# A change to a kernel

A Trainium2 kernel in Tile for eight cores. Each change is traced through the code before it is run; then its result is given, and at the end why.

## The inputs

From the reference program:

~~~python
kernel_name = 'mk_decoder_preln_d1_seqx_r4_7b2e3e'
~~~

The reference program's inputs, by name, type and shape, before any split over the cores:

~~~text
x: bfloat16 [4, 512, 512]
ctx_512: bfloat16 [4, 1601, 128]
L0_attn_wq: bfloat16 [512, 512]
L0_attn_bq: bfloat16 [512]
L0_attn_wk: bfloat16 [512, 512]
L0_attn_bk: bfloat16 [512]
L0_attn_wv: bfloat16 [512, 512]
L0_attn_bv: bfloat16 [512]
L0_attn_wo: bfloat16 [512, 512]
L0_attn_bo: bfloat16 [512]
L0_xattn_Wq: bfloat16 [512, 512]
L0_xattn_Wkv_expand: bfloat16 [1024, 128]
L0_xattn_Wout: bfloat16 [512, 512]
L0_ffn_proj1: bfloat16 [2048, 512]
L0_ffn_proj1_bias: bfloat16 [2048]
L0_ffn_proj2: bfloat16 [512, 2048]
L0_ffn_proj2_bias: bfloat16 [512]
L0_ffn_gate_w: bfloat16 [512, 8]
~~~

## The kernel

This version passes the check below.

~~~python
from contextlib import ExitStack
import concourse.bass as bass
from concourse import mybir
from concourse.libnrt import PhysicalAddress
from concourse.replica_groups import get_dma_mask_from_physical, logical_to_physical_core_id
BF = mybir.dt.bfloat16
F32 = mybir.dt.float32
I32 = mybir.dt.int32
AF = mybir.ActivationFunctionType
ALU = mybir.AluOpType
AX = mybir.AxisListType
ET = mybir.EngineType
P = 128
H = 16
SCALE = 1.0 / (32.0 ** 0.5)
EPS = 1e-5
RZ_LO, RZ_HI = 1e-28, 1e28
NEG = -3e38
F, L = 1, 0
CHIP = [list(range(8))]
def input_shard_spec():
    return {
        "x": (("core_a", "core_b"), None, None),
        "ctx_512": (("core_a", "core_b"), None, None),
    }
def kernel(tc, ins, outs):
    nc = tc.nc
    out = outs[0]
    x, ctx = ins["x"], ins["ctx_512"]
    with ExitStack() as es:
        wp = es.enter_context(tc.tile_pool(name="w", bufs=1))
        sb = es.enter_context(tc.tile_pool(name="sb", bufs=2))
        attn_scope = es.enter_context(ExitStack())
        ap = attn_scope.enter_context(tc.tile_pool(name="ap", bufs=1))
        early_scope = es.enter_context(ExitStack())
        wa = early_scope.enter_context(tc.tile_pool(name="wa", bufs=1))
        ps_s = es.enter_context(tc.tile_pool(name="ps_s", bufs=3, space=bass.MemoryType.PSUM))
        ps_p = es.enter_context(tc.tile_pool(name="ps_p", bufs=2, space=bass.MemoryType.PSUM))
        def pp(shape=(P, 512), dt=F32):
            return ps_p.tile(list(shape), dt, name="pp")
        def ss(shape=(P, 2, 512), dt=F32):
            return ps_s.tile(list(shape), dt, name="ss")
        xv = x[0].rearrange("(t i p) d -> i t p d", p=2, t=2)
        xin = [wa.tile([P, 2, 512], BF, name=f"xin{t}") for t in range(2)]
        for t in (F, L):
            nc.sync.dma_start(out=xin[t][:, 0, :], in_=xv[:, t, 0])
            nc.scalar.dma_start(out=xin[t][:, 1, :], in_=xv[:, t, 1])
        def wT(pool, name, src, rows, cols):
            t = pool.tile([P, cols // P, rows], BF, name=name)
            nc.sync.dma_start_transpose(out=t[:], in_=src)
            return t
        def colbias16(name, src, n):
            b16 = wp.tile([P, n // P], BF, name=name)
            with nc.allow_non_contiguous_dma(reason="small bias"):
                nc.sync.dma_start(out=b16[:], in_=src.rearrange("(m p) -> p m", p=P))
            return b16
        def rowbias(name, src, n=512):
            b16 = wp.tile([P, n], BF, name=name)
            nc.sync.dma_start(out=b16[:], in_=src.unsqueeze(0).to_broadcast([P, n]))
            return b16
        ctxT = wT(wp, "ctxT", ctx[0, 0:512, :], 512, 128)
        wkvT = wT(wp, "wkvT", ins["L0_xattn_Wkv_expand"][:, :], 1024, 128)
        pid_s = nc.sync.partition_id()
        lo_s = nc.sync.snap((pid_s % 2) * 256)
        hi_s = nc.sync.snap(((pid_s + 1) % 2) * 256)
        mine_s, theirs_s = bass.ds(lo_s, 256), bass.ds(hi_s, 256)
        wkT = wT(wa, "wkT", ins["L0_attn_wk"][mine_s, :], 256, 512)
        wqT = wT(wa, "wqT", ins["L0_attn_wq"][mine_s, :], 256, 512)
        bq = colbias16("bq", ins["L0_attn_bq"][mine_s], 256)
        wvT = wT(wa, "wvT", ins["L0_attn_wv"][mine_s, :], 256, 512)
        bv = rowbias("bv", ins["L0_attn_bv"][mine_s], 256)
        bo = rowbias("bo", ins["L0_attn_bo"][:])
        woT = wp.tile([P, 4, 512], BF, name="woT")
        for i, half in enumerate((mine_s, theirs_s)):
            nc.sync.dma_start_transpose(out=woT[:, 2 * i:2 * i + 2, :], in_=ins["L0_attn_wo"][:, half])
        w2qT = wT(wp, "w2qT", ins["L0_xattn_Wq"][:, :], 512, 512)
        p1b16 = colbias16("p1b16", ins["L0_ffn_proj1_bias"][:], 2048)
        p2b = rowbias("p2b", ins["L0_ffn_proj2_bias"][:])
        def late_loads():
            return (wT(wp, "w2oT", ins["L0_xattn_Wout"][:, :], 512, 512),
                    wT(wp, "p1T", ins["L0_ffn_proj1"][:, :], 2048, 512),
                    wT(wp, "p2T", ins["L0_ffn_proj2"][:, :], 512, 2048))
        pid_v = nc.vector.partition_id()
        par_v, par_v1 = nc.vector.snap(pid_v % 2), nc.vector.snap((pid_v + 1) % 2)
        par_g = nc.gpsimd.snap(nc.gpsimd.partition_id() % 2)
        onesf = wp.tile([P, P], F32, name="onesf")
        nc.vector.memset(onesf[:], 1.0)
        mhalf = wp.tile([P, 1], F32, name="mhalf")
        nc.vector.memset(mhalf[:], -0.5)
        warm = wp.tile([P, 1], F32, name="warm")
        nc.scalar.activation(warm[:], onesf[:, 0:1], AF.Exp)
        ident = wp.tile([P, P], BF, name="ident")
        nc.gpsimd.affine_select(out=ident[:], in_=onesf[:], pattern=[[-1, P]], base=0, channel_multiplier=1,
                                compare_op=ALU.is_equal, fill=0.0)
        vaug = wp.tile([P, 4, H // 2, 33], BF, name="vaug")
        v2aug = wp.tile([P, 4, H, 33], BF, name="v2aug")
        nc.vector.memset(vaug[:, :, :, 32:33], 1.0)
        nc.vector.memset(v2aug[:, :, :, 32:33], 1.0)
        onesb = wp.tile([P, 1], BF, name="onesb")
        nc.vector.memset(onesb[:], 1.0)
        zero = wp.tile([P, 512], BF, name="zero")
        nc.gpsimd.memset(zero[:], 0.0)
        junk = pp()
        masks = wp.tile([P, 2, 64], BF, name="masks")
        rzs = wp.tile([P, 64], F32, name="rzs")
        for p_ in range(2):
            nc.gpsimd.affine_select(out=masks[:, p_, :], in_=onesf[:, 0:64], pattern=[[2, 64]], base=p_,
                                    channel_multiplier=-1, compare_op=ALU.is_ge, fill=0.0)
        m2 = wp.tile([P, 2, 64], BF, name="m2")
        for a in range(2):
            nc.gpsimd.tensor_copy(m2[:, a, :], masks[:, bass.ds(par_g, 1), :].rearrange("p o f -> p (o f)"))
        def ln_stats(src, tag, bufs=2):
            st = sb.tile([P, 6], F32, name="st" + tag, bufs=bufs)
            nc.vector.bn_stats(out=st[:], in_=src)
            mv = sb.tile([P, 2], F32, name="mv" + tag, bufs=bufs)
            nc.vector.bn_aggr(out=mv[:], in_=st[:])
            ve = sb.tile([P, 1], F32, name="ve" + tag, bufs=bufs)
            nc.vector.tensor_scalar(ve[:], mv[:, 1:2], EPS, None, op0=ALU.add)
            rs = sb.tile([P, 1], F32, name="rs" + tag, bufs=bufs)
            nc.gpsimd.tensor_tensor(rs[:], ve[:], mhalf[:], op=ALU.pow)
            return mv, rs
        def keep_warm(ps, n):
            for _ in range(n):
                nc.tensor.matmul(ps, zero[:, 0:P], zero[:], start=True, stop=True, skip_group_check=True)
        def ln_first(srcs_):
            mk = lambda shape, dt, nm: [sb.tile(shape, dt, name=nm, bufs=4) for _ in range(4)]
            st, mv = mk([P, 6], F32, "sta"), mk([P, 2], F32, "mva")
            ve, rs, nb = mk([P, 1], F32, "vea"), mk([P, 1], F32, "rsa"), mk([P, 1], F32, "nba")
            h = mk([P, 512], BF, "ha")
            def aggr(ii):
                for i in ii:
                    nc.vector.bn_aggr(out=mv[i][:], in_=st[i][:])
                for i in ii:
                    nc.vector.tensor_scalar(ve[i][:], mv[i][:, 1:2], EPS, None, op0=ALU.add)
                    nc.gpsimd.tensor_tensor(rs[i][:], ve[i][:], mhalf[:], op=ALU.pow)
            def scale_act(i):
                nc.vector.tensor_scalar(nb[i][:], mv[i][:, 0:1], rs[i][:], -1.0, op0=ALU.mult, op1=ALU.mult)
                nc.scalar.activation(h[i][:], srcs_[i], AF.Identity, bias=nb[i][:], scale=rs[i][:])
            nc.vector.bn_stats(out=st[0][:], in_=srcs_[0])
            nc.vector.bn_stats(out=st[1][:], in_=srcs_[1])
            aggr((0, 1))
            nc.vector.bn_stats(out=st[2][:], in_=srcs_[2])
            scale_act(0)
            nc.vector.bn_stats(out=st[3][:], in_=srcs_[3])
            scale_act(1)
            aggr((2, 3))
            for i in (2, 3):
                nc.vector.tensor_scalar(h[i][:], srcs_[i], mv[i][:, 0:1], rs[i][:], op0=ALU.subtract, op1=ALU.mult)
            return h, rs
        def ln_apply(src, stats, tag, bufs=2):
            mv, rs = stats
            h = sb.tile([P, 512], BF, name="h" + tag, bufs=bufs)
            nc.vector.tensor_scalar(h[:], src, mv[:, 0:1], rs[:], op0=ALU.subtract, op1=ALU.mult)
            return h
        def h_transpose(h, dstT, evac):
            pt = pp((P, 4, P), BF)
            for k in range(4):
                nc.tensor.transpose(pt[:, k, :], h[:, k * P:(k + 1) * P], ident[:])
            if evac is None:
                return lambda: nc.vector.tensor_copy(dstT, pt[:])
            if evac == "act":
                nc.scalar.copy(dstT, pt[:])
            else:
                nc.vector.tensor_copy(dstT, pt[:])
        def ln(src, tag):
            return ln_apply(src, ln_stats(src, tag), tag)
        hAB = [wp.tile([P, 2, 4, P], BF, name=f"hAB{t}") for t in range(2)]
        kT = wp.tile([P, 2, 512], BF, name="kT")
        k2T = wp.tile([P, 4, 512], BF, name="k2T")
        qT = [wp.tile([P, 2, 2, P], BF, name=f"qT{t}") for t in range(2)]
        ob = [wp.tile([P, 256], BF, name=f"ob{t}") for t in range(2)]
        sendx = [wp.tile([P, 264], BF, name=f"sendx{t}") for t in range(2)]
        recvx = [wp.tile([P, 264], BF, name=f"recvx{t}") for t in range(2)]
        rzp = wp.tile([P, 2, 8], F32, name="rzp")
        q2T = [wp.tile([P, 4, P], BF, name=f"q2T{t}") for t in range(2)]
        xown = [wp.tile([P, 512], BF, name=f"xown{t}") for t in range(2)]
        x2 = [wp.tile([P, 512], F32, name=f"x2_{t}") for t in range(2)]
        x2hl = [wp.tile([P, 2, 512], BF, name=f"x2hl{t}") for t in range(2)]
        x3b = [wp.tile([P, 512], F32, name=f"x3b{t}") for t in range(2)]
        gT = [wp.tile([P, 16, P], BF, name=f"gT{t}") for t in range(2)]
        p1b = wp.tile([P, 16], F32, name="p1b")
        pieces = [(F, 0, 512), (L, 0, 256), (L, 256, 256)]
        mine = [wp.tile([P, n], BF, name=f"mine{i}") for i, (t, c0, n) in enumerate(pieces)]
        every = [wp.tile([P, 8, n], BF, name=f"every{i}") for i, (t, c0, n) in enumerate(pieces)]
        def hj(j):
            return hAB[j // 2][:, j % 2]
        def bcol(b):
            return b[:].unsqueeze(2).to_broadcast([P, 4, P])
        def proj_T(w, rhs, dst, bias, evac="dve", big=False, warm=0):
            ps = ss((P, 4, P)) if big else pp((P, 4, P))
            keep_warm(ps[:].rearrange("p a b -> p (a b)"), warm)
            for m in range(4):
                for k in range(4):
                    nc.tensor.matmul(ps[:, m, :], w[:, k, m * P:(m + 1) * P], rhs[:, k, :], start=k == 0, stop=k == 3)
            if bias is not None:
                nc.vector.tensor_tensor(dst, ps[:], bcol(bias), op=ALU.add)
            elif evac == "act":
                nc.scalar.copy(dst, ps[:])
            else:
                nc.vector.tensor_copy(dst, ps[:])
        def proj_k_half(ps, g, t):
            for k in range(4):
                nc.tensor.matmul(ps[:, 2 * t:2 * t + 2, :], wkT[:, k, g * P:(g + 1) * P], hAB[t][:, :, k, :],
                                 start=k == 0, stop=k == 3, skip_group_check=True)
        def proj_k_out(ps, g):
            src = ps[:].rearrange("p j q -> p (j q)")
            if g == 0:
                nc.scalar.copy(kT[:, g, :], src)
            else:
                nc.vector.tensor_copy(kT[:, g, :], src)
        def proj_q(t, g):
            ps = pp((P, 2 * P))
            for k in range(4):
                nc.tensor.matmul(ps[:], wqT[:, k, g * P:(g + 1) * P], hAB[t][:, :, k, :], start=k == 0, stop=k == 3)
            def evac():
                for p_, slot in enumerate((par_v, par_v1)):
                    dst = qT[t][:, g, bass.ds(slot, 1), :].rearrange("p o q -> p (o q)")
                    nc.vector.tensor_scalar(dst, ps[:, p_ * P:(p_ + 1) * P], bqf[:, g:g + 1], None, op0=ALU.add)
            return evac
        def proj_v(j):
            ps = pp((P, 256))
            for k in range(4):
                nc.tensor.matmul(ps[:], hj(j)[:, k, :], wvT[:, k, :], start=k == 0, stop=k == 3)
            return lambda: nc.vector.tensor_tensor(vaug[:, j, :, 0:32], ps[:].rearrange("p (h d) -> p h d", d=32),
                                                   bv[:].rearrange("p (h d) -> p h d", d=32), op=ALU.add)
        def k2(m):
            ps = pp()
            nc.tensor.matmul(ps[:], wkvT[:, 0, m * P:(m + 1) * P], ctxT[:, 0, :], start=True, stop=True)
            return lambda: nc.vector.tensor_copy(k2T[:, m, :], ps[:])
        def k2_pair(a):
            ps = ss()
            for i in range(2):
                m = 2 * a + i
                nc.tensor.matmul(ps[:, i, :], wkvT[:, 0, m * P:(m + 1) * P], ctxT[:, 0, :], start=True, stop=True)
            return lambda: nc.scalar.copy(k2T[:, 2 * a:2 * a + 2, :], ps[:])
        def v2_pair(a):
            ps = ss()
            for i in range(2):
                t = 2 * a + i
                nc.tensor.matmul(ps[:, i, :], ctxT[:, 0, t * P:(t + 1) * P], wkvT[:, 0, 512:1024], start=True, stop=True)
            return lambda: nc.scalar.copy(v2aug[:, 2 * a:2 * a + 2, :, 0:32], ps[:].rearrange("p t (h d) -> p t h d", d=32))
        def v2(t, copy=nc.vector.tensor_copy):
            ps = pp()
            nc.tensor.matmul(ps[:], ctxT[:, 0, t * P:(t + 1) * P], wkvT[:, 0, 512:1024], start=True, stop=True)
            return lambda: copy(v2aug[:, t, :, 0:32], ps[:].rearrange("p (h d) -> p h d", d=32))
        SELF = [(j, 0, j * P, P) for j in range(4)]
        CROSS = [[(1, 64, 0, 64), (0, 0, 64, P)],
                 [(3, 64, 0, 64), (2, 0, 64, P), (0, 0, 192, P), (1, 0, 320, P)]]
        PVORD = [[1, 0], [3, 2, 0, 1]]
        def scores(g, qT_, kT_, blocks, dst, off):
            tiles = [ss(), ss()]
            width = blocks[-1][2] + blocks[-1][3]
            for (j, q0, c0, w) in blocks:
                for h in range(4):
                    nc.tensor.matmul(tiles[h // 2][:, h % 2, c0:c0 + w], kT_[32 * h:32 * h + 32, g, j * P:(j + 1) * P],
                                     qT_[32 * h:32 * h + 32, g, q0:q0 + w], start=True, stop=True, skip_group_check=True)
            for a in range(2):
                nc.scalar.activation(dst[:, 2 * a:2 * a + 2, off:off + width], tiles[a][:, :, 0:width], AF.Exp, scale=SCALE)
        def s_self(t, sl, g):
            pT = ap.tile([P, 4, 512], BF, name="pT", bufs=8)
            scores(g, qT[t][:, :, sl, :], kT, SELF, pT, 0)
            return pT
        def s_cross(t, g):
            dst = pT2[t][g]
            scores(g, q2T[t], k2T, CROSS[t], dst, 64)
            return dst
        def mask(t, *gs):
            for g in gs:
                dst = pT2[t][g]
                mb = m2[:].rearrange("p a f -> p (a f)").unsqueeze(1).to_broadcast([P, 4, P])
                nc.vector.tensor_tensor(dst[:, :, 64:192], dst[:, :, 64:192], mb, op=ALU.mult)
        def pv_mm(gs, pts, v_, order, warm=0):
            bank = pp()
            keep_warm(bank[:], warm)
            ps = bank[:, 0:132 * len(gs)].rearrange("p (h d) -> p h d", d=33)
            n = len(order)
            for gi, g in enumerate(gs):
                for h in range(4):
                    for i, j in enumerate(order):
                        nc.tensor.matmul(ps[:, 4 * gi + h, :], pts[gi][:, h, i * P:(i + 1) * P],
                                         v_[:, j, 4 * g + h, :], start=i == 0, stop=i == n - 1)
            return ps
        def pv_out(ps, rz, dst):
            nc.vector.reciprocal(rz, ps[:, :, 32])
            nc.vector.tensor_tensor(dst.rearrange("p (h d) -> p h d", d=32), ps[:, :, 0:32],
                                    rz.unsqueeze(2).to_broadcast([P, ps.shape[1], 32]), op=ALU.mult)
        def o_transpose(chunks):
            pt = pp((P, 4, P), BF)
            for k in range(4):
                nc.tensor.transpose(pt[:, k, :], chunks[k], ident[:])
            oT = sb.tile([P, 4, P], BF, name="oT")
            return oT, lambda: nc.vector.tensor_copy(oT[:], pt[:])
        def chunks_of(*tiles):
            return [tl[:, k * P:(k + 1) * P] for tl in tiles for k in range(4 // len(tiles))]
        def o_proj(oT, w, res, dst, warm=0):
            ps = pp()
            keep_warm(ps[:], warm)
            for k in range(4):
                nc.tensor.matmul(ps[:], oT[:, k, :], w[:, k, :], start=k == 0, stop=k == 3)
            nc.vector.tensor_tensor(dst[:], ps[:], res[:], op=ALU.add)
        def x2_split(t):
            nc.gpsimd.tensor_copy(x2hl[t][:, 0, :], x2[t][:])
            nc.gpsimd.tensor_tensor(x2hl[t][:, 1, :], x2[t][:], x2hl[t][:, 0, :], op=ALU.subtract)
        def o2_res(t, warm=0):
            ps = pp()
            keep_warm(ps[:], warm)
            for i in range(2):
                nc.tensor.matmul(ps[:], ident[:], x2hl[t][:, i, :], start=i == 0, stop=False)
            return ps
        def x3_out(t, ps):
            nc.vector.tensor_copy(x3[t][:], ps[:])
        def res_mm(t, big):
            ps = ss((P, 512)) if big else pp()
            nc.tensor.matmul(ps[:], ident[:], xown[t][:], start=True, stop=False)
            nc.tensor.matmul(ps[:], ident[:], bo[:], start=False, stop=False)
            return ps
        def o_mm(ps, oT, w, between=None):
            for k in range(4):
                if k == 2 and between is not None:
                    between()
                nc.tensor.matmul(ps[:], oT[:, k, :], w[:, k, :], start=False, stop=k == 3)
        def ffn_up(t, h3T_, q0, q1, ps0=None):
            for quad in range(q0, q1):
                ps = ps0 if ps0 is not None else ss((P, 4, P))
                for mm in range(4):
                    m = 4 * quad + mm
                    for k in range(4):
                        nc.tensor.matmul(ps[:, mm, :], p1T[:, k, m * P:(m + 1) * P], h3T_[:, k, :], start=k == 0, stop=k == 3)
                for mm in range(4):
                    m = 4 * quad + mm
                    nc.scalar.activation(gT[t][:, m, :], ps[:, mm, :], AF.Gelu, bias=p1b[:, m:m + 1])
        def ffn_down(t, c0, n, between=None):
            ps = ss((P, n))
            for k in range(16):
                if k == 12 and between is not None:
                    between()
                nc.tensor.matmul(ps[:], gT[t][:, k, :], p2T[:, k, c0:c0 + n], start=k == 0, stop=k == 15)
            return ps
        bqf = wp.tile([P, 2], F32, name="bqf")
        S4 = [0, 1, 2, 3]
        with tc.manual_schedule(engines={ET.PE, ET.DVE, ET.Activation, ET.Pool}):
            for i in range(12):
                nc.tensor.matmul(junk[:], zero[:, 0:P], zero[:], start=True, stop=True)
            TOK = [2 * F, 2 * F + 1, 2 * L, 2 * L + 1]
            srcs = [xin[j // 2][:, j % 2, :] for j in TOK]
            hs, rs = ln_first(srcs)
            for r in recvx:
                nc.gpsimd.tensor_copy(r[:, 0:1], rs[3][:])
            k2_out = []
            for i, (j, evac) in enumerate(zip(TOK, ("act", "act", "act", "dve"))):
                h_transpose(hs[i], hj(j), evac)
                if i < 2:
                    k2_out.append(k2_pair(i))
            nc.vector.tensor_copy(bqf[:], bq[:])
            for e in k2_out:
                e()
        ob2 = [sb.tile([P, 512], BF, name="ob2") for _ in range(2)]
        h2T = [sb.tile([P, 4, P], BF, name="h2T") for _ in range(2)]
        h3T = [sb.tile([P, 4, P], BF, name="h3T") for _ in range(2)]
        x3 = [sb.tile([P, 512], F32, name="x3") for _ in range(2)]
        pTs, c = {}, {}
        def S(t, sl, g):
            pTs[t, sl, g] = s_self(t, sl, g)
        def S2(t, g):
            c[t, g] = s_cross(t, g)
        def pv1(t, sl):
            ps = pv_mm((0, 1), [pTs[t, sl, g] for g in (0, 1)], vaug, S4)
            def evac():
                if sl:
                    pv_out(ps, rzp[:, t, :], sendx[t][:, 0:256])
                    nc.vector.tensor_copy(sendx[t][:, 256:264], rzp[:, t, :])
                else:
                    pv_out(ps, rzs[:, 8 * t:8 * t + 8], ob[t][:])
            return evac
        def pv2(t, *gs, warm=0):
            ps = pv_mm(gs, [c[t, g] for g in gs], v2aug, PVORD[t], warm)
            z, n = 16 + 16 * t + 4 * gs[0], 4 * len(gs)
            return lambda: pv_out(ps, rzs[:, z:z + n], ob2[t][:, 128 * gs[0]:128 * gs[0] + 32 * n])
        def q2_half(t, a):
            ps = pp((P, 2, P))
            for i in range(2):
                m = 2 * a + i
                for k in range(4):
                    nc.tensor.matmul(ps[:, i, :], w2qT[:, k, m * P:(m + 1) * P], h2T[t][:, k, :], start=k == 0, stop=k == 3)
            return lambda: nc.vector.tensor_copy(q2T[t][:, 2 * a:2 * a + 2, :], ps[:])
        def x2_out(t, r):
            nc.vector.tensor_copy(x2[t][:], r[:])
        MANUAL = {ET.PE, ET.DVE, ET.Activation, ET.Pool}
        def to_partner(cc, t):
            for arm in tc.SwitchCoreId([ET.Pool], n=512):
                node = arm.node_id_4
                rank = arm.logical % 8
                peer = logical_to_physical_core_id(arm.logical - rank + (rank ^ 1), node)
                me = int(arm) % 128
                pa = PhysicalAddress.from_phys(peer, node_id=node)
                cc.remote_dma(recvx[t][:], sendx[t][:], remote_sem=cc.sems[t], pid=pa.pnc, routing_id=pa.rid,
                              dma_engine_mask=get_dma_mask_from_physical(me, peer))
                cc.wait_inc(cc.sems[t], bin(get_dma_mask_from_physical(peer, me)).count("1"), acquire=[recvx[t][:]])
        with tc.collective(replica_groups=CHIP, alternate_barrier_sems=True, shared_outs=[r[:] for r in recvx], sems=2) as cc:
            with tc.manual_schedule(engines=MANUAL):
                psk = [ss((P, 4, P)) for _ in range(2)]
                proj_k_half(psk[0], 0, F)
                proj_k_half(psk[0], 0, L)
                proj_k_out(psk[0], 0)
                e = proj_q(F, 0)
                e()
                proj_k_half(psk[1], 1, F)
                proj_k_half(psk[1], 1, L)
                S(F, 1, 0)
                f = proj_q(F, 1)
                proj_k_out(psk[1], 1)
                f()
                e = proj_v(0)
                e()
                S(F, 1, 1)
                e = proj_v(1)
                e()
                e = proj_v(2)
                e()
                e = proj_v(3)
                e()
                S(F, 0, 0)
                e = proj_q(L, 0)
                e()
                e = proj_q(L, 1)
                e()
                S(F, 0, 1)
                e = pv1(F, 1)
                e()
            to_partner(cc, F)
            with tc.manual_schedule(engines=MANUAL):
                nc.gpsimd.tensor_copy(p1b[:], p1b16[:])
                for t in (F, L):
                    nc.gpsimd.tensor_copy(xown[t][:], xin[t][:, bass.ds(par_g, 1), :].rearrange("p o d -> p (o d)"))
                early_scope.close()
                cross_scope = es.enter_context(ExitStack())
                ac = cross_scope.enter_context(tc.tile_pool(name="ac", bufs=1))
                pT2 = [[ac.tile([P, 4, 256 * (t + 1)], BF, name=f"pT2_{t}_{g}") for g in range(4)] for t in range(2)]
                for t in (F, L):
                    for g in range(4):
                        nc.gpsimd.memset(pT2[t][g][:, :, 0:64], 0.0)
                S(L, 1, 0)
                e = v2(0)
                f = pv1(F, 0)
                e()
                f()
                S(L, 1, 1)
                oT, e = o_transpose(chunks_of(ob[F], recvx[F]))
                rF = res_mm(F, False)
                e()
                o_mm(rF, oT, woT, between=lambda: S(L, 0, 0))
                st = ln_stats(rF[:], "b")
                x2_out(F, rF)
                f = pv1(L, 1)
                S(L, 0, 1)
                hF = ln_apply(x2[F][:], st, "b")
                f()
                v2b = v2_pair(1)
            to_partner(cc, L)
        w2oT, p1T, p2T = late_loads()
        with tc.manual_schedule(engines=MANUAL):
            f = h_transpose(hF, h2T[F][:], None)
            f()
            x2_split(F)
            e = q2_half(F, 0)
            v2b()
            f = pv1(L, 0)
            e()
            f()
            S2(F, 0)
            e = q2_half(F, 1)
            oT, f = o_transpose(chunks_of(ob[L], recvx[L]))
            e()
            f()
            rL = res_mm(L, False)
            S2(F, 1)
            o_mm(rL, oT, woT)
            S2(F, 2)
            mask(F, 0)
            st = ln_stats(rL[:], "b")
            x2_out(L, rL)
            hL = ln_apply(x2[L][:], st, "b")
            x2_split(L)
            e = v2(1)
            S2(F, 3)
            e()
            f = h_transpose(hL, h2T[L][:], None)
            f()
            g = pv2(F, 0)
            mask(F, 1)
            e = q2_half(L, 0)
            g()
            e()
            g = pv2(F, 1)
            S2(L, 0)
            g()
            mask(F, 2)
            f = q2_half(L, 1)
            f()
            mask(F, 3)
            g = pv2(F, 2)
            S2(L, 1)
            g()
            g = pv2(F, 3)
            g()
            S2(L, 2)
            mask(L, 0)
            ps = o2_res(F)
            oT, e = o_transpose(chunks_of(ob2[F]))
            e()
            S2(L, 3)
            for k in range(4):
                nc.tensor.matmul(ps[:], oT[:, k, :], w2oT[:, k, :], start=False, stop=k == 3)
            mask(L, 1)
            mask(L, 2)
            mask(L, 3)
            st = ln_stats(ps[:], "c")
            x3_out(F, ps)
            h = ln_apply(x3[F][:], st, "c")
            nc.gpsimd.tensor_tensor(x3b[F][:], x3[F][:], p2b[:], op=ALU.add)
            up0 = ss((P, 4, P))
            keep_warm(up0[:].rearrange("p a b -> p (a b)"), 3)
            e = pv2(L, 0, 1)
            f = h_transpose(h, h3T[F][:], None)
            f()
            e()
            nc.scalar.preload_act_table(AF.Gelu)
            keep_warm(up0[:].rearrange("p a b -> p (a b)"), 1)
            ffn_up(F, h3T[F], 0, 1, up0)
            e = pv2(L, 2, 3)
            e()
            ffn_up(F, h3T[F], 1, 2)
            oT, e = o_transpose(chunks_of(ob2[L]))
            e()
            ffn_up(F, h3T[F], 2, 3)
            ps = o2_res(L)
            for k in range(4):
                nc.tensor.matmul(ps[:], oT[:, k, :], w2oT[:, k, :], start=False, stop=k == 3)
            st = ln_stats(ps[:], "c")
            x3_out(L, ps)
            ffn_up(F, h3T[F], 3, 4)
            h = ln_apply(x3[L][:], st, "c")
            nc.gpsimd.tensor_tensor(x3b[L][:], x3[L][:], p2b[:], op=ALU.add)
            nc.gpsimd.tensor_copy(every[0][:, 0, 0:1], x3b[L][:, 0:1])
            psA = ffn_down(F, 0, 512, between=lambda: h_transpose(h, h3T[L][:], "dve"))
            nc.vector.tensor_tensor(mine[0][:], psA[:], x3b[F][:], op=ALU.add)
            ffn_up(L, h3T[L], 0, 2)
            for t in range(2):
                nc.vector.tensor_copy(rzs[:, 48 + 8 * t:56 + 8 * t], recvx[t][:, 256:264])
            okt = wp.tile([P, 64], F32, name="okt")
            nc.vector.tensor_scalar(okt[:], rzs[:], RZ_LO, None, op0=ALU.is_gt)
            nc.vector.scalar_tensor_tensor(okt[:], rzs[:], RZ_HI, okt[:], op0=ALU.is_lt, op1=ALU.mult)
            okm = wp.tile([P, 1], BF, name="okm")
            nc.vector.tensor_reduce(okm[:], okt[:], axis=AX.X, op=ALU.min)
            fl = pp((P, 1))
            flag = wp.tile([1, 1], I32, name="flag")
            nc.tensor.matmul(fl[0:1, :], okm[:], onesb[:], start=True, stop=True)
            nc.vector.tensor_scalar(flag[:], fl[0:1, :], 127.5, None, op0=ALU.is_lt)
            ffn_up(L, h3T[L], 2, 4)
            psBC = [ffn_down(L, 0, 256), ffn_down(L, 256, 256)]
        cross_scope.close()
        attn_scope.close()
        bad = nc.values_load(flag[0:1, 0:1], min_val=0, max_val=1)
        scope = dict(locals())
        with tc.If(bad > 0, preferred_fallthrough_block=False):
            with tc.tile_pool(name="fb", bufs=1) as fb:
                exact_attention(nc, fb, scope)
        ov = out[:, :, :].rearrange("b (t i p) d -> t i b p d", p=2, t=2)
        with tc.collective(replica_groups=CHIP, alternate_barrier_sems=True, shared_outs=[e[:] for e in every], sems=len(pieces)) as cc:
            for i in (1, 2):
                c0 = pieces[i][1]
                nc.vector.tensor_tensor(mine[i][:], psBC[i - 1][:], x3b[L][:, c0:c0 + 256], op=ALU.add)
            for arm in tc.SwitchCoreId([ET.Pool, ET.SP], n=512):
                node = arm.node_id_4
                rank = arm.logical % 8
                base = arm.logical - rank
                root = logical_to_physical_core_id(base, node)
                if rank:
                    pa = PhysicalAddress.from_phys(root, node_id=node)
                    mask = get_dma_mask_from_physical(int(arm) % 128, root)
                    for i in range(len(pieces)):
                        cc.remote_dma(every[i][:, rank, :], mine[i][:], remote_sem=cc.sems[i], pid=pa.pnc,
                                      routing_id=pa.rid, dma_engine_mask=mask)
                else:
                    total = sum(
                        bin(get_dma_mask_from_physical(logical_to_physical_core_id(base + r, node), root)).count("1")
                        for r in range(1, 8))
                    cc.wait_entry_barrier(synchronizes=[e[:] for e in every])
                    for i, (t, c0, n) in enumerate(pieces):
                        nc.gpsimd.tensor_copy(every[i][:, 0, :], mine[i][:])
                        cc.wait_inc(cc.sems[i], total, acquire=[every[i][:]])
                        ev = every[i][:].rearrange("i (b p) d -> i b p d", p=2)
                        if n == 512:
                            nc.sync.dma_start(out=ov[t], in_=ev)
                        else:
                            for p_ in range(2):
                                nc.sync.dma_start(out=ov[t, :, :, p_, c0:c0 + n], in_=ev[:, :, p_, :])
def exact_attention(nc, fb, v):
    pp, ss = v["pp"], v["ss"]
    ident, par_v = v["ident"], v["par_v"]
    def o_T(ob):
        obf = ob[:].rearrange("p g h d -> p (g h d)")
        oT, e = v["o_transpose"](v["chunks_of"](obf))
        e()
        return oT
    def attention(t, qT_, kT_, v_, tmap, negm, ob):
        for hd in range(H):
            g, r = hd // 4, 32 * (hd % 4)
            s = ss((P, 512))
            nc.tensor.matmul(s[:], qT_[r:r + 32, g, :], kT_[r:r + 32, g, :], start=True, stop=True)
            src = s[:]
            if negm is not None:
                sm = fb.tile([P, 512], F32, name="fsm")
                nc.vector.tensor_tensor(sm[:], src, negm, op=ALU.add)
                src = sm[:]
            mx = fb.tile([P, 1], F32, name="fmx")
            nc.vector.tensor_reduce(mx[:], src, axis=AX.X, op=ALU.max)
            nm = fb.tile([P, 1], F32, name="fnm")
            nc.vector.tensor_scalar(nm[:], mx[:], -SCALE, None, op0=ALU.mult)
            pn = fb.tile([P, 512], BF, name="fpn")
            nc.scalar.activation(pn[:], src, AF.Exp, scale=SCALE, bias=nm[:])
            pt = ss((P, 4, P), BF)
            for k in range(4):
                nc.tensor.transpose(pt[:, k, :], pn[:, k * P:(k + 1) * P], ident[:])
            pT = fb.tile([P, 4, P], BF, name="fpT")
            nc.vector.tensor_copy(pT[:], pt[:])
            o = pp((P, 33))
            for j in range(4):
                nc.tensor.matmul(o[:], pT[:, j, :], v_[:, tmap[j], hd, :], start=j == 0, stop=j == 3)
            rz = fb.tile([P, 1], F32, name="frz")
            nc.vector.reciprocal(rz[:], o[:, 32:33])
            nc.vector.tensor_scalar(ob[:, g, hd % 4, :], o[:, 0:32], rz[:], None, op0=ALU.mult)
    ins, hAB = v["ins"], v["hAB"]
    def full_T(name):
        nat = fb.tile([P, 4, 512], BF, name="fnat")
        nc.sync.dma_start(out=nat[:], in_=ins[name][:, :].rearrange("(m p) d -> p m d", p=P))
        w = fb.tile([P, 4, 512], BF, name="f" + name)
        for k in range(4):
            pt = pp((P, 4, P), BF)
            for m in range(4):
                nc.tensor.transpose(pt[:, m, :], nat[:, m, k * P:(k + 1) * P], ident[:])
            nc.vector.tensor_copy(w[:, k, :], pt[:].rearrange("p m q -> p (m q)"))
        return w
    def column(name):
        b16 = fb.tile([P, 4], BF, name="f" + name)
        with nc.allow_non_contiguous_dma(reason="small bias"):
            nc.sync.dma_start(out=b16[:], in_=ins[name][:].rearrange("(m p) -> p m", p=P))
        return b16[:].unsqueeze(2)
    wq, wk, wv, wo = (full_T(f"L0_attn_w{c}") for c in "qkvo")
    bq, bk = column("L0_attn_bq"), column("L0_attn_bk")
    bv = fb.tile([P, 512], BF, name="fbv")
    nc.sync.dma_start(out=bv[:], in_=ins["L0_attn_bv"][:].unsqueeze(0).to_broadcast([P, 512]))
    kTb = fb.tile([P, 4, 512], BF, name="kTb")
    vaug = fb.tile([P, 4, H, 33], BF, name="fvaug")
    nc.vector.memset(vaug[:, :, :, 32:33], 1.0)
    for m in range(4):
        ps = pp()
        for t in range(2):
            for k in range(4):
                nc.tensor.matmul(ps[:, 256 * t:256 * t + 256], wk[:, k, m * P:(m + 1) * P], hAB[t][:, :, k, :],
                                 start=k == 0, stop=k == 3, skip_group_check=True)
        nc.vector.tensor_tensor(kTb[:, m, :], ps[:], bk[:, m, :].to_broadcast([P, 512]), op=ALU.add)
        ps = pp()
        for k in range(4):
            nc.tensor.matmul(ps[:], hAB[m // 2][:, m % 2, k, :], wv[:, k, :], start=k == 0, stop=k == 3)
        nc.vector.tensor_tensor(vaug[:, m, :, 0:32], ps[:].rearrange("p (h d) -> p h d", d=32),
                                bv[:].rearrange("p (h d) -> p h d", d=32), op=ALU.add)
    for t in (F, L):
        hown = fb.tile([P, 4, P], BF, name="fhown")
        nc.vector.tensor_copy(hown[:], hAB[t][:, bass.ds(par_v, 1)].rearrange("p o k q -> p (o k) q"))
        qTf = fb.tile([P, 4, P], BF, name="fqT")
        ps = pp((P, 4, P))
        for m in range(4):
            for k in range(4):
                nc.tensor.matmul(ps[:, m, :], wq[:, k, m * P:(m + 1) * P], hown[:, k, :], start=k == 0, stop=k == 3)
        nc.vector.tensor_tensor(qTf[:], ps[:], bq.to_broadcast([P, 4, P]), op=ALU.add)
        negs = fb.tile([P, 2, 512], BF, name="fnegs")
        for p_ in range(2):
            nc.gpsimd.affine_select(out=negs[:, p_, :], in_=v["zero"][:], pattern=[[-1, 512]], base=256 * t + p_,
                                    channel_multiplier=2, compare_op=ALU.is_ge, fill=NEG)
        negm = fb.tile([P, 512], BF, name="fnegm")
        nc.vector.tensor_copy(negm[:], negs[:, bass.ds(par_v, 1), :].rearrange("p o f -> p (o f)"))
        ob = fb.tile([P, 4, 4, 32], BF, name="fob")
        attention(t, qTf, kTb, vaug, [0, 1, 2, 3], None, ob)
        r = v["res_mm"](t, False)
        v["o_mm"](r, o_T(ob), wo)
        h = v["ln"](r[:], "b")
        v["x2_out"](t, r)
        h2T = fb.tile([P, 4, P], BF, name="fh2T")
        v["h_transpose"](h, h2T[:], "dve")
        v["proj_T"](v["w2qT"], h2T, v["q2T"][t][:], None)
        ob = fb.tile([P, 4, 4, 32], BF, name="fob")
        attention(t, v["q2T"][t], v["k2T"], v["v2aug"], [0, 1, 2, 3], negm[:], ob)
        x3 = fb.tile([P, 512], F32, name="x3")
        v["o_proj"](o_T(ob), v["w2oT"], v["x2"][t], x3)
        h3T = fb.tile([P, 4, P], BF, name="fh3T")
        v["h_transpose"](v["ln"](x3[:], "c"), h3T[:], "dve")
        nc.gpsimd.tensor_tensor(v["x3b"][t][:], x3[:], v["p2b"][:], op=ALU.add)
        v["ffn_up"](t, h3T, 0, 4)
        ps = v["ffn_down"](t, 0, 512)
        if t == F:
            nc.vector.tensor_tensor(v["mine"][0][:], ps[:], v["x3b"][t][:], op=ALU.add)
        else:
            for i in range(2):
                nc.vector.tensor_copy(v["psBC"][i][:], ps[:, 256 * i:256 * i + 256])
~~~

## The check

Each version is built for the chip and then run in the instruction-level simulator with its race detector on. The run must end, and the outputs must be finite and agree with the reference within bounds. A version can fail by a data race, a semaphore race, a deadlock, NaN or inf, wrong values, a read of memory that it has not written, or a refusal by the build. The simulator fills memory that was never written with NaN and refuses most reads of bytes that still belong to an earlier tile. Tile gives a tile its slot at its first write; tiles of one tag take their slots in the order in which the code first writes them, while other ready work may be reordered; a deadlock over slots is found when the kernel is built.

## Change 1, to the kernel above

~~~diff
--- before.py
+++ after.py
@@ -34,12 +34,16 @@
         ap = attn_scope.enter_context(tc.tile_pool(name="ap", bufs=1))
         early_scope = es.enter_context(ExitStack())
         wa = early_scope.enter_context(tc.tile_pool(name="wa", bufs=1))
-        ps_s = es.enter_context(tc.tile_pool(name="ps_s", bufs=3, space=bass.MemoryType.PSUM))
-        ps_p = es.enter_context(tc.tile_pool(name="ps_p", bufs=2, space=bass.MemoryType.PSUM))
-        def pp(shape=(P, 512), dt=F32):
-            return ps_p.tile(list(shape), dt, name="pp")
-        def ss(shape=(P, 2, 512), dt=F32):
-            return ps_s.tile(list(shape), dt, name="ss")
+        psum = es.enter_context(tc.tile_pool(name="ps", bufs=1, space=bass.MemoryType.PSUM))
+        turn = {"pp": 0, "ss": 0}
+        def slot(kind, n, shape, dt, s):
+            s = turn[kind] if s is None else s
+            turn[kind] = (s + 1) % n
+            return psum.tile(list(shape), dt, name=f"{kind}{s}")
+        def pp(shape=(P, 512), dt=F32, s=None):
+            return slot("pp", 2, shape, dt, s)
+        def ss(shape=(P, 2, 512), dt=F32, s=None):
+            return slot("ss", 3, shape, dt, s)
         xv = x[0].rearrange("(t i p) d -> i t p d", p=2, t=2)
         xin = [wa.tile([P, 2, 512], BF, name=f"xin{t}") for t in range(2)]
         for t in (F, L):
@@ -152,8 +156,8 @@
             h = sb.tile([P, 512], BF, name="h" + tag, bufs=bufs)
             nc.vector.tensor_scalar(h[:], src, mv[:, 0:1], rs[:], op0=ALU.subtract, op1=ALU.mult)
             return h
-        def h_transpose(h, dstT, evac):
-            pt = pp((P, 4, P), BF)
+        def h_transpose(h, dstT, evac, pt=None):
+            pt = pp((P, 4, P), BF) if pt is None else pt
             for k in range(4):
                 nc.tensor.transpose(pt[:, k, :], h[:, k * P:(k + 1) * P], ident[:])
             if evac is None:
@@ -233,6 +237,10 @@
                 m = 2 * a + i
                 nc.tensor.matmul(ps[:, i, :], wkvT[:, 0, m * P:(m + 1) * P], ctxT[:, 0, :], start=True, stop=True)
             return lambda: nc.scalar.copy(k2T[:, 2 * a:2 * a + 2, :], ps[:])
+        def v2_last(t):
+            ps = ss((P, 512))
+            nc.tensor.matmul(ps[:], ctxT[:, 0, t * P:(t + 1) * P], wkvT[:, 0, 512:1024], start=True, stop=True)
+            return lambda: nc.scalar.copy(v2aug[:, t, :, 0:32], ps[:].rearrange("p (h d) -> p h d", d=32))
         def v2_pair(a):
             ps = ss()
             for i in range(2):
@@ -247,8 +255,8 @@
         CROSS = [[(1, 64, 0, 64), (0, 0, 64, P)],
                  [(3, 64, 0, 64), (2, 0, 64, P), (0, 0, 192, P), (1, 0, 320, P)]]
         PVORD = [[1, 0], [3, 2, 0, 1]]
-        def scores(g, qT_, kT_, blocks, dst, off):
-            tiles = [ss(), ss()]
+        def scores(g, qT_, kT_, blocks, dst, off, slots=(None, None)):
+            tiles = [ss(s=i) for i in slots]
             width = blocks[-1][2] + blocks[-1][3]
             for (j, q0, c0, w) in blocks:
                 for h in range(4):
@@ -260,38 +268,43 @@
             pT = ap.tile([P, 4, 512], BF, name="pT", bufs=8)
             scores(g, qT[t][:, :, sl, :], kT, SELF, pT, 0)
             return pT
-        def s_cross(t, g):
+        def s_cross(t, g, slots):
             dst = pT2[t][g]
-            scores(g, q2T[t], k2T, CROSS[t], dst, 64)
+            scores(g, q2T[t], k2T, CROSS[t], dst, 64, slots)
             return dst
         def mask(t, *gs):
             for g in gs:
                 dst = pT2[t][g]
                 mb = m2[:].rearrange("p a f -> p (a f)").unsqueeze(1).to_broadcast([P, 4, P])
                 nc.vector.tensor_tensor(dst[:, :, 64:192], dst[:, :, 64:192], mb, op=ALU.mult)
-        def pv_mm(gs, pts, v_, order, warm=0):
-            bank = pp()
-            keep_warm(bank[:], warm)
-            ps = bank[:, 0:132 * len(gs)].rearrange("p (h d) -> p h d", d=33)
+        def pv_bank(n, ps=None):
+            ps = pp() if ps is None else ps
+            return ps[:, 0:132 * n].rearrange("p (h d) -> p h d", d=33)
+        def pv_mm(ps, gi, g, pt, v_, order):
             n = len(order)
-            for gi, g in enumerate(gs):
-                for h in range(4):
-                    for i, j in enumerate(order):
-                        nc.tensor.matmul(ps[:, 4 * gi + h, :], pts[gi][:, h, i * P:(i + 1) * P],
-                                         v_[:, j, 4 * g + h, :], start=i == 0, stop=i == n - 1)
-            return ps
+            for h in range(4):
+                for i, j in enumerate(order):
+                    nc.tensor.matmul(ps[:, 4 * gi + h, :], pt[:, h, i * P:(i + 1) * P], v_[:, j, 4 * g + h, :],
+                                     start=i == 0, stop=i == n - 1)
         def pv_out(ps, rz, dst):
             nc.vector.reciprocal(rz, ps[:, :, 32])
             nc.vector.tensor_tensor(dst.rearrange("p (h d) -> p h d", d=32), ps[:, :, 0:32],
                                     rz.unsqueeze(2).to_broadcast([P, ps.shape[1], 32]), op=ALU.mult)
-        def o_transpose(chunks):
-            pt = pp((P, 4, P), BF)
+        def o_transpose(chunks, s=None):
+            pt = pp((P, 4, P), BF, s=s)
             for k in range(4):
                 nc.tensor.transpose(pt[:, k, :], chunks[k], ident[:])
             oT = sb.tile([P, 4, P], BF, name="oT")
             return oT, lambda: nc.vector.tensor_copy(oT[:], pt[:])
         def chunks_of(*tiles):
             return [tl[:, k * P:(k + 1) * P] for tl in tiles for k in range(4 // len(tiles))]
+        def o_chunks(ob, k0, n, s=None):
+            pt = pp((P, n, P), BF, s=s)
+            for k in range(n):
+                nc.tensor.transpose(pt[:, k, :], ob[:, (k0 + k) * P:(k0 + k + 1) * P], ident[:])
+            oT = sb.tile([P, n, P], BF, name=f"oT_{n}_{k0}", bufs=1)
+            nc.scalar.copy(oT[:], pt[:])
+            return [oT[:, k, :] for k in range(n)]
         def o_proj(oT, w, res, dst, warm=0):
             ps = pp()
             keep_warm(ps[:], warm)
@@ -301,16 +314,15 @@
         def x2_split(t):
             nc.gpsimd.tensor_copy(x2hl[t][:, 0, :], x2[t][:])
             nc.gpsimd.tensor_tensor(x2hl[t][:, 1, :], x2[t][:], x2hl[t][:, 0, :], op=ALU.subtract)
-        def o2_res(t, warm=0):
-            ps = pp()
-            keep_warm(ps[:], warm)
+        def o2_res(t, ps=None):
+            ps = pp() if ps is None else ps
             for i in range(2):
                 nc.tensor.matmul(ps[:], ident[:], x2hl[t][:, i, :], start=i == 0, stop=False)
             return ps
         def x3_out(t, ps):
             nc.vector.tensor_copy(x3[t][:], ps[:])
-        def res_mm(t, big):
-            ps = ss((P, 512)) if big else pp()
+        def res_mm(t, big, s=None):
+            ps = ss((P, 512)) if big else pp(s=s)
             nc.tensor.matmul(ps[:], ident[:], xown[t][:], start=True, stop=False)
             nc.tensor.matmul(ps[:], ident[:], bo[:], start=False, stop=False)
             return ps
@@ -361,27 +373,43 @@
         pTs, c = {}, {}
         def S(t, sl, g):
             pTs[t, sl, g] = s_self(t, sl, g)
-        def S2(t, g):
-            c[t, g] = s_cross(t, g)
+        def S2(t, g, slots=(None, None)):
+            c[t, g] = s_cross(t, g, slots)
+        def pv1_part(ps, t, sl, g):
+            pv_mm(ps, g, g, pTs[t, sl, g], vaug, S4)
+        def pv1_out(ps, t, sl):
+            if sl:
+                pv_out(ps, rzp[:, t, :], sendx[t][:, 0:256])
+                nc.vector.tensor_copy(sendx[t][:, 256:264], rzp[:, t, :])
+            else:
+                pv_out(ps, rzs[:, 8 * t:8 * t + 8], ob[t][:])
         def pv1(t, sl):
-            ps = pv_mm((0, 1), [pTs[t, sl, g] for g in (0, 1)], vaug, S4)
-            def evac():
-                if sl:
-                    pv_out(ps, rzp[:, t, :], sendx[t][:, 0:256])
-                    nc.vector.tensor_copy(sendx[t][:, 256:264], rzp[:, t, :])
-                else:
-                    pv_out(ps, rzs[:, 8 * t:8 * t + 8], ob[t][:])
-            return evac
-        def pv2(t, *gs, warm=0):
-            ps = pv_mm(gs, [c[t, g] for g in gs], v2aug, PVORD[t], warm)
-            z, n = 16 + 16 * t + 4 * gs[0], 4 * len(gs)
-            return lambda: pv_out(ps, rzs[:, z:z + n], ob2[t][:, 128 * gs[0]:128 * gs[0] + 32 * n])
-        def q2_half(t, a):
+            ps = pv_bank(2)
+            for g in (0, 1):
+                pv1_part(ps, t, sl, g)
+            return lambda: pv1_out(ps, t, sl)
+        def pv2_part(ps, gi, t, g):
+            pv_mm(ps, gi, g, c[t, g], v2aug, PVORD[t])
+        def pv2_out(ps, t, g0, n):
+            z = 16 + 16 * t + 4 * g0
+            pv_out(ps, rzs[:, z:z + 4 * n], ob2[t][:, 128 * g0:128 * (g0 + n)])
+        def pv2(t, *gs, ps=None):
+            ps = pv_bank(len(gs), ps)
+            for gi, g in enumerate(gs):
+                pv2_part(ps, gi, t, g)
+            return lambda: pv2_out(ps, t, gs[0], len(gs))
+        def q2_col(t, ps, i, m):
+            for k in range(4):
+                nc.tensor.matmul(ps[:, i, :], w2qT[:, k, m * P:(m + 1) * P], h2T[t][:, k, :], start=k == 0, stop=k == 3)
+        def q2_pair(t):
             ps = pp((P, 2, P))
+            for m in range(2):
+                q2_col(t, ps, m, m)
+                nc.vector.tensor_copy(q2T[t][:, m, :], ps[:, m, :])
+        def q2_half(t, a, s=None):
+            ps = pp((P, 2, P), s=s)
             for i in range(2):
-                m = 2 * a + i
-                for k in range(4):
-                    nc.tensor.matmul(ps[:, i, :], w2qT[:, k, m * P:(m + 1) * P], h2T[t][:, k, :], start=k == 0, stop=k == 3)
+                q2_col(t, ps, i, 2 * a + i)
             return lambda: nc.vector.tensor_copy(q2T[t][:, 2 * a:2 * a + 2, :], ps[:])
         def x2_out(t, r):
             nc.vector.tensor_copy(x2[t][:], r[:])
@@ -462,74 +490,80 @@
             f = h_transpose(hF, h2T[F][:], None)
             f()
             x2_split(F)
-            e = q2_half(F, 0)
+            own = pv_bank(2)
+            pv1_part(own, L, 0, 0)
+            v2c = v2_last(1)
             v2b()
-            f = pv1(L, 0)
+            v2c()
+            q2_pair(F)
+            pv1_part(own, L, 0, 1)
+            S2(F, 0)
+            pv1_out(own, L, 0)
+            pq, po = turn["pp"] ^ 1, turn["pp"]
+            e = q2_half(F, 1, pq)
+            oT, f = o_transpose(chunks_of(ob[L], recvx[L]), po)
+            f()
             e()
+            S2(F, 1)
+            mask(F, 0)
+            rL = res_mm(L, False, po)
+            sl = turn["ss"]
+            sa, sb_, sc = (sl + 1) % 3, (sl + 2) % 3, sl
+            o_mm(rL, oT, woT, between=lambda: S2(F, 2))
+            mask(F, 1)
+            st = ln_stats(rL[:], "b")
+            o01 = pv_bank(2)
+            pv2_part(o01, 0, F, 0)
+            S2(F, 3)
+            pv2_part(o01, 1, F, 1)
+            mask(F, 2)
+            oF = o2_res(F, ss((P, 512), s=sa))
+            pv2_out(o01, F, 0, 2)
+            g2 = pv2(F, 2, ps=ss((P, 512), s=sb_))
+            oT01 = o_chunks(ob2[F], 0, 2, pq)
+            nc.scalar.copy(x2[L][:], rL[:])
+            hL = ln_apply(rL[:], st, "b")
+            f = h_transpose(hL, h2T[L][:], None, ss((P, 4, P), BF, s=sc))
+            x2_split(L)
+            mask(F, 3)
+            g2()
             f()
-            S2(F, 0)
-            e = q2_half(F, 1)
-            oT, f = o_transpose(chunks_of(ob[L], recvx[L]))
+            g3 = pv2(F, 3, ps=pp(s=pq))
+            g3()
+            def o2_part(k, lhs):
+                nc.tensor.matmul(oF[:], lhs, w2oT[:, k, :], start=False, stop=k == 3)
+            o2_part(0, oT01[0])
+            oT2 = o_chunks(ob2[F], 2, 1)
+            q2_pair(L)
+            o2_part(1, oT01[1])
+            oT3 = o_chunks(ob2[F], 3, 1)
+            S2(L, 0, (sc, sb_))
+            o2_part(2, oT2[0])
+            o2_part(3, oT3[0])
+            e = q2_half(L, 1)
+            S2(L, 1, (sc, sb_))
+            st = ln_stats(oF[:], "c")
+            x3_out(F, oF)
             e()
+            h = ln_apply(x3[F][:], st, "c")
+            nc.gpsimd.tensor_tensor(x3b[F][:], x3[F][:], p2b[:], op=ALU.add)
+            S2(L, 2, (sa, sc))
+            wl = pp()
+            keep_warm(wl[:], 3)
+            f = h_transpose(h, h3T[F][:], None)
+            S2(L, 3, (sb_, sa))
+            mask(L, 0)
             f()
-            rL = res_mm(L, False)
-            S2(F, 1)
-            o_mm(rL, oT, woT)
-            S2(F, 2)
-            mask(F, 0)
-            st = ln_stats(rL[:], "b")
-            x2_out(L, rL)
-            hL = ln_apply(x2[L][:], st, "b")
-            x2_split(L)
-            e = v2(1)
-            S2(F, 3)
-            e()
-            f = h_transpose(hL, h2T[L][:], None)
-            f()
-            g = pv2(F, 0)
-            mask(F, 1)
-            e = q2_half(L, 0)
-            g()
-            e()
-            g = pv2(F, 1)
-            S2(L, 0)
-            g()
-            mask(F, 2)
-            f = q2_half(L, 1)
-            f()
-            mask(F, 3)
-            g = pv2(F, 2)
-            S2(L, 1)
-            g()
-            g = pv2(F, 3)
-            g()
-            S2(L, 2)
-            mask(L, 0)
-            ps = o2_res(F)
-            oT, e = o_transpose(chunks_of(ob2[F]))
-            e()
-            S2(L, 3)
-            for k in range(4):
-                nc.tensor.matmul(ps[:], oT[:, k, :], w2oT[:, k, :], start=False, stop=k == 3)
             mask(L, 1)
             mask(L, 2)
             mask(L, 3)
-            st = ln_stats(ps[:], "c")
-            x3_out(F, ps)
-            h = ln_apply(x3[F][:], st, "c")
-            nc.gpsimd.tensor_tensor(x3b[F][:], x3[F][:], p2b[:], op=ALU.add)
-            up0 = ss((P, 4, P))
-            keep_warm(up0[:].rearrange("p a b -> p (a b)"), 3)
-            e = pv2(L, 0, 1)
-            f = h_transpose(h, h3T[F][:], None)
-            f()
+            nc.scalar.preload_act_table(AF.Gelu)
+            ffn_up(F, h3T[F], 0, 1)
+            e = pv2(L, 0, 1, ps=wl)
             e()
-            nc.scalar.preload_act_table(AF.Gelu)
-            keep_warm(up0[:].rearrange("p a b -> p (a b)"), 1)
-            ffn_up(F, h3T[F], 0, 1, up0)
+            ffn_up(F, h3T[F], 1, 2)
             e = pv2(L, 2, 3)
             e()
-            ffn_up(F, h3T[F], 1, 2)
             oT, e = o_transpose(chunks_of(ob2[L]))
             e()
             ffn_up(F, h3T[F], 2, 3)
~~~

### Trace

1. The hunks in order.
- Pools: `ps_s` (bufs=3) and `ps_p` (bufs=2) become one pool `ps` with bufs=1 and five tags, pp0, pp1, ss0, ss1, ss2. `slot` takes the tag from `turn` or from `s`.
- `h_transpose`: optional `pt`.
- `v2_last(t)`: one ss tile, ACT copy into `v2aug[:, t]`.
- `scores`, `s_cross`, `S2`: explicit ss slots.
- `pv_mm` is split into `pv_bank` and a per-g matmul loop; `warm` is gone.
- `o_transpose`, `res_mm`: optional `s`. `o_chunks`: a PSUM transpose, then an ACT copy to tags oT_2_0, oT_1_2, oT_1_3. `o2_res`: optional tile.
- `pv1_part`, `pv1_out`, `pv2_part`, `pv2_out`, `q2_col`, `q2_pair` are new helpers.
- The main schedule after `late_loads` is reordered with explicit slots. `exact_attention` and everything from `ffn_up(F, h3T[F], 2, 3)` on have no hunk.

2. Space. A pp tile is at most 512 fp32, one 2 KiB bank; an ss tile is 2 x 512 fp32, two banks. 2 + 3·2 = 8 banks, the whole PSUM, as the Trainium skill's PSUM page counts it. The BF tiles are smaller than the tag maximum. SBUF growth is 256·2 + 128·2 + 128·2 = 1 KiB per partition, which is small.

3. pp tags in the rewritten block: is some first write waiting on work behind it? Call `own`'s bank a. `own` takes a, `q2_pair(F)` takes b. Then `turn["pp"]` is a, so `po` = a and `pq` = b.
- `q2_half(F, 1, pq)` needs the copies inside `q2_pair`, earlier on DVE.
- `o_transpose(..., po)` needs `pv1_out(own, L, 0)`, earlier on DVE, and that follows both `pv1_part` calls on PE.
- `rL` on po needs `f()`, already issued.
- `o01` takes b after `e()`; `o_chunks(..., pq)` takes b after `pv2_out(o01, F, 0, 2)`; `g3` takes b after the ACT copy in `o_chunks`.
- `oT2` takes a after `nc.scalar.copy(x2[L][:], rL[:])` and `ln_apply(rL[:], ...)`, both earlier.
- `q2_pair(L)` is b after `g3()`, `oT3` is a, `q2_half(L, 1)` is b, `wl` is a, `h_transpose(h, h3T[F])` is b. `pv2(L, 2, 3)` takes a after `wl` is read by `e()`; `o_transpose` takes b; `o2_res(L)` takes a.
Every release stands earlier in code order than the write that needs it, so there is no cycle here.

4. ss tags in the same block. At `sl = turn["ss"]`, sc = sl, sa = sl+1, sb_ = sl+2.
- `S2(F, 2)` takes sc, sa. `S2(F, 3)` takes sb_, sc, the latter after the first exp of `S2(F, 2)`.
- `oF` takes sa after the second exp. `g2` takes sb_ and the `hL` transpose takes sc, both after the exps of `S2(F, 3)`.
- `S2(L, 0)` on sc, sb_ needs `g2()` and `f()`, both earlier on DVE. `S2(L, 1)` is the same pair.
- `S2(L, 2)` on sa, sc needs `x3_out(F, oF)` and `ln_stats(oF[:], ...)`. Those need `o2_part(3, ...)`, which PE has already issued.
- `S2(L, 3)` on sb_, sa: the exps before it release both.
The main line passes.

5. Data and operands of the new reads. `v2aug` index 0 is written by `v2(0)`, 2 and 3 by `v2_pair(1)`, 1 by `v2_last(1)`; all precede `pv2_part(o01, 0, F, 0)`. `S2(F, 0)` reads `q2T[F]` at g = 0 only, written inside `q2_pair`; g = 2, 3 come from `q2_half(F, 1, pq)` and are read after `e()`. `mask(F, g)` precedes each `pv2_part` of that g in code. `x2[L]` is written by ACT before `x2_split(L)`. ACT reading PSUM and writing SBUF in bf16 is legal by the Trainium skill's PSUM page. In `q2_pair` PE writes column 1 of a bank while DVE copies column 0; Tile serializes two engines in one bank of one tensor, so no collision.

6. Accumulation groups. `oF` is opened by `start=i == 0` and closed at k == 3, alone in the first bank of its slot; `pv` groups in one bank open and close one after the other. The bits rule of the Trainium skill's PSUM page is kept: no second start lands inside an open group.

7. Who else calls `pp` and `ss`? `exact_attention` does, through `scope`, and its body sits under `tc.If(bad > 0, ...)`, which the build schedules whatever `bad` is at run time. What does it find in the ss tags?
Count from `S2(L, 3, (sb_, sa))`: turn = (sa+1)%3 = sb_. Call sb_ 0, the next 1, the next 2 (relative numbers).
- `ffn_up(F)` quads 0 to 3: 0, 1, 2, 0. turn = 1.
- psA: 1.
- `ffn_up(L, ..., 0, 2)`: 2, 0. `ffn_up(L, ..., 2, 4)`: 1, 2.
- `psBC = [ffn_down(L, 0, 256), ffn_down(L, 256, 256)]`: 0 and 1. turn = 2.

8. Are psBC's tiles still live in the fallback? `nc.vector.tensor_copy(v["psBC"][i][:], ps[:, 256 * i:256 * i + 256])` writes them at the fallback's end, and `nc.vector.tensor_tensor(mine[i][:], psBC[i - 1][:], ...)` reads them after the If. A tile's release depends on all its accessors, so slots 0 and 1 are held past the If.

9. First trip of `attention(F, ...)`, hd = 0: `s = ss((P, 512))` gets slot 2, released by the last `ffn_up` gelu. Then `pt = ss((P, 4, P), BF)` gets slot 0. Its first write, `nc.tensor.transpose(pt[:, 0, :], ...)`, needs psBC[0] released, which needs the copy at the end of the same If body and the add after it. Both come after the transpose: the copy reads `ffn_down`'s result, which descends from `pt`. That is a cycle. In the old pool, tag "ss" had three interchangeable slots: psBC held two, and `s` and `pt` shared the third in turn, since `s` is finished by the exp before `pt` is written. With one slot per tag and a fixed rotation, that freedom is gone.

10. Can the rotation avoid it? hd = 0 alone asks for slots 2 and 0, and nothing in the fallback passes `s`, so the request is fixed at trace time. The pp calls there only rotate two tags with no long-lived holder: `fl` is read by the flag comparison before.

11. Weighing. The main schedule traces clean in slots, data and groups. The fallback's second ss request waits for a tile whose last accessors lie behind it, on every schedule. The forecast is a slot deadlock found when the kernel is built, before anything is simulated.

Verdict before the run: it deadlocks (chance of passing: 5 in 100).

### Result

The version deadlocked.

~~~text
concourse.bass_interp.DeadlockException: Deadlock detected!
Tile fnegm_4665 (needed by I-4666, InstTensorCopy from kernel.py::716) is waiting for a slot of tag 'fnegm' (without tag= or offset=, a tile's tag is its name) of pool 'fb' (bufs=1); all of that tag's slots are held by fnegm_3681.
Tile ss2_3707 (needed by I-3708, InstMatmult from kernel.py::644) is waiting for a slot of tag 'ss2' (without tag= or offset=, a tile's tag is its name) of pool 'ps' (bufs=1); all of that tag's slots are held by ss2_3434.
Tile ss1_3692 (needed by I-3693, InstMatmult from kernel.py::658) is waiting for a slot of tag 'ss1' (without tag= or offset=, a tile's tag is its name) of pool 'ps' (bufs=1); all of that tag's slots are held by ss1_3417.
If the tiles on a line above must be live at the same time, raise bufs= for their tag or give some of them another tag.
Core 0, ins I-3694, InstMatmult from kernel.py::658 deadlocked waiting for instruction I-3693, InstMatmult from kernel.py::658 to start in instruction I-3694
Core 0, ins I-3695, InstMatmult from kernel.py::658 deadlocked waiting for instruction I-3693, InstMatmult from kernel.py::658 to start in instruction I-3695
Core 0, ins I-3698, InstTensorCopy from kernel.py::660 deadlocked waiting for instruction I-3696, InstMatmult from kernel.py::658 to complete in instruction I-3698
Core 0, ins I-3698, InstTensorCopy from kernel.py::660 deadlocked waiting for instruction I-3693, InstMatmult from kernel.py::658 to complete in instruction I-3698
Core 0, ins I-3698, InstTensorCopy from kernel.py::660 deadlocked waiting for instruction I-3694, InstMatmult 
~~~

## Trying a fix

Step 9 found it: psBC holds ss1_3417 and ss2_3434 past the If. ss1_3692 is hd = 0's `pt` (line 658), ss2_3707 is hd = 1's `s` (line 644); `fnegm_4665` only follows. Fallback requests must stay on the one free tag, `turn["ss"]` after psBC.

~~~diff
--- before.py
+++ after.py
@@ -37,6 +37,7 @@
         psum = es.enter_context(tc.tile_pool(name="ps", bufs=1, space=bass.MemoryType.PSUM))
         turn = {"pp": 0, "ss": 0}
+        pin = {}
         def slot(kind, n, shape, dt, s):
-            s = turn[kind] if s is None else s
+            s = pin.get(kind, turn[kind]) if s is None else s
             turn[kind] = (s + 1) % n
             return psum.tile(list(shape), dt, name=f"{kind}{s}")
@@ -593,4 +594,5 @@
             ffn_up(L, h3T[L], 2, 4)
             psBC = [ffn_down(L, 0, 256), ffn_down(L, 256, 256)]
+            pin["ss"] = turn["ss"]
         cross_scope.close()
         attn_scope.close()
~~~

Before the pin nothing changes. After it every fallback `ss` tile uses ss0: `s` is read before `pt` is written, and the `ffn_up` and `ffn_down` tiles follow one another, so each release precedes the next first write. The two pp tags have no holder across the If. PSUM stays at 8 banks. What remains is a fault in the reordered main schedule that the build error hid; steps 3 to 6 trace that part clean. Chance of passing: 88 in 100.

The patched version passed the check.

The pass confirms that keeping `ss` on its free tag removes the cycle; it does not show that the fallback's arithmetic was run, and the patched version was not run on a chip. The patch cures the fault and keeps the explicit slots. "Fallback requests must stay on the one free tag" is too strong: the adds into `mine[i]` could be done before the `If`, with the fallback rewriting `mine[i]`, so that no `psBC` tile spans it.

## Why change 1 failed

The rule comes from the code and the message: a tag's slot frees only after the holder's last access. In the passing kernel `ps_s` had `bufs=3` under one tag, so while `psBC` held two slots, `s` and `pt` took whichever slot was free. Once `slot` puts each number in a tag of its own with `bufs=1`, a free slot of another tag no longer helps.

On a chip. The build stops while the instructions are being ordered, so no program exists and nothing reaches a chip.

The trace in hindsight. Steps 7 to 9 decided it. The recount agrees with step 7, and the message's ss1 and ss2 holders match `psBC` with sb_ = 1, which leaves ss0 free. One reason in step 9 is false: the copy into `psBC` belongs to the `t == L` pass, so its data does not descend from the `pt` of `attention(F, ...)`. It lies behind that `pt` because tiles of one tag are first written in code order, and the cycle stands. The result settles that the fallback body is scheduled whatever `bad` is. The trace named no second fault; the main schedule of steps 3 and 4 is unchanged in the patched version.

To carry over. When one pool tag with several slots is split into one-slot tags taken in rotation, list the tiles that stay live across every other caller of the allocator, a conditional fallback included, and count which tag each call there receives.
